# A change to a kernel

A Trainium2 kernel in raw Bass. Each change is traced through the code before it is run; then its result is given, and at the end why.

## The inputs

The reference program's inputs, by name, type and shape:

~~~text
L0_attn_x: float32 [1, 2048, 128]
L0_attn_W1: float32 [128, 512]
L0_attn_b1: float32 [512]
L0_attn_W2: float32 [128, 128]
L0_attn_b2: float32 [128]
L0_attn_gamma: float32 [128]
L0_attn_beta: float32 [128]
L0_ffn_w_gate: float32 [352, 128]
L0_ffn_w_up: float32 [352, 128]
L0_ffn_w_down: float32 [128, 352]
~~~

## The kernel

This version passes the check below.

~~~python
from contextlib import ExitStack
import concourse.bass as bass
from concourse import mybir
F32 = mybir.dt.float32
BF16 = mybir.dt.bfloat16
U32 = mybir.dt.uint32
ALU = mybir.AluOpType
ACT = mybir.ActivationFunctionType
AX_X = mybir.AxisListType.X
P = 128
EPS = 1e-5
BLOCK = 16
FP4_MAX = 6.0
SCALE_MIN = 1e-12
JUST_BELOW = 1.0 - 2.0 ** -22
EXPONENT = 0x7F800000
Q_TERMS = (0, 0, 1, 1, 0, 2)
K_TERMS = (0, 1, 0, 1, 2, 0)
WIDTHS = (512, 512, 512, 256, 256)
class Count:
    def __init__(self):
        self.n = 0
    def next(self):
        self.n += 1
        return self.n
def build(nc, x, W1, b1, W2, b2, gamma, beta, w_gate, w_up, w_down, out):
    _, S, D = x.shape
    FF = w_gate.shape[0]
    HD = 8
    CH = 512
    NCH = S // CH
    KT = S // P
    TPC = CH // P
    SLOTS = 8
    M = 4
    FEAT = 3
    PARTS = 5
    TERMS = len(Q_TERMS)
    RING = 3
    SB = 3
    LAG = 2
    WARM_UP = 8
    KEEP_WARM = {"y": 5, "xqT": 33, "gate": 2, "hqT": 28, "down": 2}
    FT = [(0, P), (P, P), (2 * P, FF - 2 * P)]
    NBF = FF // BLOCK
    NBD = D // BLOCK
    assert D == P and len(FT) == 3 and sum(WIDTHS) == S
    x_v = x[0].rearrange("(t p) d -> p t d", p=P)
    out_v = out[0].rearrange("(t p) d -> p t d", p=P)
    Q0 = [sum(WIDTHS[:c]) for c in range(len(WIDTHS))]
    STEPS = [(c, g, i) for c, w in enumerate(WIDTHS) for g in range(M * w // CH) for i in range(KT)]
    BEGIN = [STEPS.index((c, 0, 0)) for c in range(len(WIDTHS))] + [len(STEPS)]
    M_ORDER = (0, 2, 1, 3)
    def ms(c, g):
        per = CH // WIDTHS[c]
        return M_ORDER[g * per:(g + 1) * per]
    AV = [6 + c % 2 for c in range(len(WIDTHS))]
    def spare_bank(at):
        return 13 - AV[STEPS[at - LAG][0]] if at >= LAG else 7
    PREP_AT = {0: ("k", 3), 1: ("v", 1), 3: ("v", 2), 5: ("v", 3), 8: ("u", 0), 10: ("q", 1), 12: ("u", 1),
               14: ("q", 2), 16: ("u", 2), 18: ("q", 3), 20: ("u", 3), 25: ("w2", 0), 29: ("gate", 0),
               33: ("up", 0), 38: ("down", 0)}
    PAIR_BASE = [67, 97, 131, 161, 195, 213, 231]
    PAIR_JOBS = {0: ("y", 0), 5: ("xqT", 0), 6: ("gate", 0), 7: ("gate", 1), 8: ("up", 0), 9: ("up", 1),
                 14: ("hqT", 0), 15: ("hqT", 1), 16: ("down", 0)}
    JOB_AT = {at: (kind, i, None) for at, (kind, i) in PREP_AT.items()}
    for p, base in enumerate(PAIR_BASE):
        JOB_AT |= {base + d: (kind, i, p) for d, (kind, i) in PAIR_JOBS.items()}
    JOBS = [JOB_AT[at] for at in sorted(JOB_AT)]
    JOB_BANK = [spare_bank(at) for at in sorted(JOB_AT)]
    job_no = {job: k for k, job in enumerate(JOBS)}
    ACT_JOBS = [k for k, (kind, i, p) in enumerate(JOBS)
                if kind in ("k", "q", "v", "u") or (kind == "gate" and p is not None)]
    VEC_JOBS = [k for k in range(len(JOBS)) if k not in ACT_JOBS]
    LAST = len(PAIR_BASE)
    assert 2 * (LAST + 1) == KT
    def pair_chunk(p):
        return max(c for c in range(len(WIDTHS)) if Q0[c] <= 2 * p * P)
    with ExitStack() as ctx:
        def sb(name, shape, dt=F32):
            return ctx.enter_context(nc.sbuf_tensor(name, shape, dt))
        def sem(name):
            return ctx.enter_context(nc.semaphore(name))
        ps = ctx.enter_context(nc.psum_tensor("ps", [P, 8, CH], F32))
        ident = sb("ident", [P, P])
        mean_mat = sb("mean_mat", [P, P])
        ones_row = sb("ones_row", [1, P])
        minus_half = sb("minus_half", [P, 1])
        eps_col = sb("eps_col", [P, 1])
        zeros = sb("zeros", [P, CH], BF16)
        table_probe = sb("table_probe", [P, 1])
        x_sb = sb("x_sb", [P, KT, D])
        w1_sb = sb("w1_sb", [D, 4 * D])
        w1_qk = sb("w1_qk", [D, 2, D])
        b1_col = sb("b1_col", [P, 3])
        BV = 3 * 32
        b1v_rows = sb("b1v_rows", [BV, D])
        b1v_resid = sb("b1v_resid", [BV, D])
        b1v_parts = sb("b1v_parts", [BV, 3, D], BF16)
        ones_bf16 = sb("ones_bf16", [BV, P], BF16)
        w2_sb = sb("w2_sb", [D, D])
        b2_row = sb("b2_row", [1, D])
        gamma_col = sb("gamma_col", [P, 1])
        beta_col = sb("beta_col", [P, 1])
        beta_mat = sb("beta_mat", [P, P])
        w2_gamma = sb("w2_gamma", [D, D])
        w2_centred = sb("w2_centred", [D, D])
        y_bias = sb("y_bias", [P, D])
        wgate_n = sb("wgate_n", [P, 3, D])
        wup_n = sb("wup_n", [P, 3, D])
        wdown_n = sb("wdown_n", [P, FF])
        wgate_t = sb("wgate_t", [D, FF])
        wup_t = sb("wup_t", [D, FF])
        wdown_t = sb("wdown_t", [P, 3, D])
        xT = sb("xT", [D, S])
        feat = sb("feat", [P, FEAT, CH])
        parts = sb("parts", [P, PARTS, 3, CH], BF16)
        uT = sb("uT", [P, S])
        v_sb = sb("v_sb", [P, 2, TPC * D])
        v_pad = sb("v_pad", [P, KT, M, D])
        k_stack = sb("k_stack", [P, SLOTS, S], BF16)
        q_stack = sb("q_stack", [P, SLOTS, S], BF16)
        attn = sb("attn", [P, RING, 2, 2, CH])
        zu = sb("zu", [P, CH])
        class Rows:
            def __init__(self, buffers):
                (self.stats, self.mv, self.ve, self.rstd, self.amax, self.scale, self.rscale, self.x1p,
                 self.x1, self.xn, self.magic, self.gate, self.hqT, self.x2) = buffers
        shapes = {"stats": [P, 6], "mv": [P, 3, 2], "ve": [P, 1], "rstd": [P, 3], "amax": [P, NBF],
                  "scale": [P, NBF], "rscale": [P, NBF], "x1p": [P, D], "x1": [P, D],
                  "xn": [P, FF], "magic": [P, FF], "gate": [P, FF], "hqT": [P, 3, P], "x2": [P, D]}
        ROWS = [Rows([sb(f"{name}_{k}", shape) for name, shape in shapes.items()]) for k in "ab"]
        xqT = sb("xqT", [D, 2, P])
        TAIL_SMALL, TAIL_GATE, TAIL_UP = (6, 7), (0, 4), (1, 5)
        x_loaded = [sem(f"x_loaded{c}") for c in range(NCH)]
        zeros_ready, ident_ready, consts_ready = sem("zeros_ready"), sem("ident_ready"), sem("consts_ready")
        b1k_loaded, b1_loaded = sem("b1k_loaded"), sem("b1_loaded")
        b1v_loaded, b1v_ready = sem("b1v_loaded"), sem("b1v_ready")
        w1_loaded, w_loaded, w1_qk_ready = sem("w1_loaded"), sem("w_loaded"), sem("w1_qk_ready")
        head_mm, head_act = sem("head_mm"), sem("head_act")
        split_done = sem("split_done")
        stack_zeroed, stack_zeroed_early = sem("stack_zeroed"), sem("stack_zeroed_early")
        v_zeroed, v_zeroed_early, v_padded = sem("v_zeroed"), sem("v_zeroed_early"), sem("v_padded")
        stacked = [[sem(f"stacked{n}_{go}") for go in range(3 if n < 5 else 1)] for n in range(2 * NCH)]
        scores_ready, attn_ready = sem("scores_ready"), sem("attn_ready")
        av_done, av_taken = sem("av_done"), sem("av_taken")
        job_made, job_by_act, job_by_vec = sem("job_made"), sem("job_by_act"), sem("job_by_vec")
        w2_ready, wq_ready = sem("w2_ready"), sem("wq_ready")
        vec_order, pool_order = sem("vec_order"), sem("pool_order")
        var_ready, rstd_ready = sem("var_ready"), sem("rstd_ready")
        xq_ready, hq_ready = sem("xq_ready"), sem("hq_ready")
        tail_y, tail_xqT, tail_xqT_copied = sem("tail_y"), sem("tail_xqT"), sem("tail_xqT_copied")
        tail_gate, tail_silu, tail_up = sem("tail_gate"), sem("tail_silu"), sem("tail_up")
        tail_hqT, tail_hqT_copied, tail_down = sem("tail_hqT"), sem("tail_hqT_copied"), sem("tail_down")
        x2_ready, out_written = sem("x2_ready"), [sem(f"out_written{k}") for k in "ab"]
        HEAD = [("xT", 0, 0), ("xT", 1, 1), ("k", 0, 2), ("q", 0, 3), ("xT", 2, 4), ("k", 1, 5), ("xT", 3, 7),
                ("v", 0, 6), ("k", 2, 7)]
        head_last = {job[2]: n for n, job in enumerate(HEAD)}
        head_no = {job[:2]: n for n, job in enumerate(HEAD)}
        SPLITS = [("k", 0), ("q", 0), ("k", 1), ("k", 2), ("k", 3), ("q", 1), ("q", 2), ("q", 3)]
        split_no = {job: n for n, job in enumerate(SPLITS)}
        W_LOADS = 9
        block = ctx.enter_context(nc.Block())
        GOES = (slice(0, None, 4), slice(2, None, 4), slice(1, None, 2))
        GO_OF = (0, 2, 1, 2)
        def stack(eng, n, go):
            kind, c = SPLITS[n]
            to, terms = (k_stack, K_TERMS) if kind == "k" else (q_stack, Q_TERMS)
            for part in range(3):
                eng.wait_ge(split_done, 3 * n + part + 1)
                for t in (t for t in range(TERMS) if terms[t] == part):
                    eng.dma_start(to[t::8, GOES[go], c * CH:(c + 1) * CH],
                                  parts[GOES[go], n % PARTS, part, :]).then_inc(stacked[n][go], 16)
        def stack_all(eng, n):
            kind, c = SPLITS[n]
            to, terms = (k_stack, K_TERMS) if kind == "k" else (q_stack, Q_TERMS)
            for part in range(3):
                eng.wait_ge(split_done, 3 * n + part + 1)
                for t in (t for t in range(TERMS) if terms[t] == part):
                    eng.dma_start(to[t::8, :, c * CH:(c + 1) * CH],
                                  parts[:, n % PARTS, part, :]).then_inc(stacked[n][0], 16)
        def wait_stack(eng, n, go=0):
            eng.wait_ge(stacked[n][go], 16 * TERMS)
        @block.sync
        def _(sp):
            sp.dma_start(x_sb[:, 0:TPC, :], x_v[:, 0:TPC, :]).then_inc(x_loaded[0], 16)
            sp.dma_start(w1_sb[:, :], W1).then_inc(w1_loaded, 16)
            for c in range(1, NCH):
                tiles = slice(c * TPC, (c + 1) * TPC)
                sp.dma_start(x_sb[:, tiles, :], x_v[:, tiles, :]).then_inc(x_loaded[c], 16)
            sp.wait_ge(zeros_ready, 2)
            for part in range(3):
                sp.dma_start(b1v_rows[32 * part:32 * part + 1, :],
                             b1[D:2 * D].rearrange("(a n) -> a n", a=1)).then_inc(b1v_loaded, 16)
            sp.wait_ge(stack_zeroed_early, 1)
            stack(sp, split_no[("k", 0)], 0)
            sp.wait_ge(stack_zeroed, 1)
            for c in range(1, NCH):
                stack(sp, split_no[("k", c)], 0)
            sp.wait_ge(stack_zeroed, 2)
            for go in (1, 2):
                for c in range(NCH):
                    stack(sp, split_no[("k", c)], go)
            sp.wait_ge(stack_zeroed, 3)
            for c in range(1, NCH):
                stack_all(sp, split_no[("q", c)])
            for n in range(KT):
                sp.wait_ge(x2_ready, n + 1)
                sp.dma_start(out_v[:, n, :], ROWS[n % 2].x2[:, :]).then_inc(out_written[n % 2], 16)
            for k in range(2):
                sp.wait_ge(out_written[k], 16 * (KT // 2))
        @block.gpsimd
        def _(pool):
            order = Count()
            def link(ins):
                ins.then_inc(pool_order, 1)
                pool.wait_ge(pool_order, order.next())
            link(pool.memset(ident[:, :], 0.0))
            pool.affine_select(out=ident[:, :], in_=ident[:, :], compare_op=ALU.not_equal, fill=1.0,
                               base=0, pattern=[[-1, P]], channel_multiplier=1).then_inc(ident_ready, 1)
            with nc.allow_non_contiguous_dma(reason="biases onto partitions"):
                for i in (2, 1):
                    col = b1[(i + 1) * D:(i + 2) * D].rearrange("(h s d a) -> h d s a", h=2, d=HD, a=1)
                    for half in range(2):
                        pool.dma_start(b1_col[half * 64:half * 64 + 64, i:i + 1], col[half]).then_inc(
                            b1k_loaded if i == 2 else b1_loaded, 16)
                pool.dma_start(b1_col[:, 0:1], b1[0:D].rearrange("(p a) -> p a", a=1)).then_inc(b1_loaded, 16)
            k_slots = k_stack[:, :, :].rearrange("p (a m) n -> p a m n", m=M)
            q_slots = q_stack[:, :, :].rearrange("p (a m) n -> p a m n", m=M)
            def zero(to):
                return pool.memset(to, 0.0)
            for a in range(2):
                done = zero(k_slots[:, a, 0, CH:S])
            done.then_inc(stack_zeroed, 1)
            pool.memset(ones_row[:, :], 1.0)
            pool.memset(mean_mat[:, :], 1.0 / D)
            pool.memset(minus_half[:, :], -0.5)
            pool.memset(eps_col[:, :], EPS)
            pool.memset(beta_mat[:, :], 1.0).then_inc(consts_ready, 1)
            pool.wait_ge(stack_zeroed_early, 2)
            stack(pool, split_no[("q", 0)], 0)
            def pad_v(c):
                if c == 0:
                    pool.wait_ge(v_zeroed_early, 1)
                    pool.wait_ge(head_act, head_no[("v", 0)] + 1)
                else:
                    pool.wait_ge(v_zeroed, c)
                    pool.wait_ge(job_by_act, ACT_JOBS.index(job_no[("v", c, None)]) + 1)
                for m in range(M):
                    src = v_sb[:, c % 2, :].rearrange("p (t j n) -> p t j n", t=TPC, j=4)
                    to = v_pad[:, c * TPC:(c + 1) * TPC, m, :].rearrange("p t (j n) -> p t j n", j=4)
                    cols = slice(m * HD, (m + 1) * HD)
                    last = pool.tensor_copy(to[:, :, :, cols], src[:, :, :, cols])
                last.then_inc(v_padded, 1)
            pad_v(0)
            zero(v_pad[:, TPC:2 * TPC, :, :]).then_inc(v_zeroed, 1)
            pad_v(1)
            zero(v_pad[:, 2 * TPC:3 * TPC, :, :]).then_inc(v_zeroed, 1)
            pad_v(2)
            zero(v_pad[:, 3 * TPC:4 * TPC, :, :]).then_inc(v_zeroed, 1)
            pad_v(3)
            for a in range(2):
                for m in range(1, M):
                    zero(q_slots[:, a, m, 0:CH])
                    done = zero(k_slots[:, a, m, :])
            done.then_inc(stack_zeroed, 1)
            pool.wait_ge(stack_zeroed, 2)
            for go in (1, 2):
                stack(pool, split_no[("q", 0)], go)
            for s in range(SLOTS):
                done = zero(q_stack[:, s, CH:S])
            done.then_inc(stack_zeroed, 1)
            loads = [(w2_sb[:, :], W2), (gamma_col[:, :], gamma.rearrange("(p a) -> p a", a=1)),
                     (beta_col[:, :], beta.rearrange("(p a) -> p a", a=1)),
                     (b2_row[:, :], b2.rearrange("(a n) -> a n", a=1))]
            for to, w in ((wgate_n, w_gate), (wup_n, w_up)):
                loads += [(to[:, 0:2, :], w[0:2 * P, :].rearrange("(t p) d -> p t d", p=P)),
                          (to[0:FT[2][1], 2, :], w[2 * P:FF, :])]
            loads.append((wdown_n[:, :], w_down))
            assert len(loads) == W_LOADS
            with nc.allow_non_contiguous_dma(reason="gamma and beta onto partitions"):
                for to, frm in loads:
                    pool.dma_start(to, frm).then_inc(w_loaded, 16)
            var_no = Count()
            for p in range(LAST + 1):
                for which in range(3):
                    for r in ROWS:
                        pool.wait_ge(var_ready, var_no.next())
                        link(pool.tensor_tensor(r.ve[:, :], r.mv[:, which, 1:2], eps_col[:, :], ALU.add))
                        pool.tensor_tensor(r.rstd[:, which:which + 1], r.ve[:, :], minus_half[:, :],
                                           ALU.pow).then_inc(rstd_ready, 1)
        @block.tensor
        def _(pe):
            def mm(to, lhsT, rhs, start=True, stop=True):
                return pe.matmul(to, lhsT, rhs, start=start, stop=stop, skip_group_check=True)
            def project(bank, kind, c):
                w = {"u": w1_sb[:, 0:D], "q": w1_qk[:, 0, :], "k": w1_qk[:, 1, :]}[kind]
                return mm(ps[:, bank, :], w, xT[:, c * CH:(c + 1) * CH])
            def project_v(bank, c):
                for i in range(TPC):
                    to = ps[:, bank, i * P:(i + 1) * P]
                    t = (c * TPC + i) * P
                    mm(to, xT[:, t:t + P], w1_sb[:, D:2 * D], start=(i == 0), stop=False)
                return mm(ps[:, bank, :], ones_bf16[:, :],
                          b1v_parts[:, 0:1, :].broadcast_to([BV, TPC, D]), start=False)
            pe.wait_ge(zeros_ready, 1)
            for _ in range(WARM_UP):
                mm(ps[:, 7, :], zeros[:, 0:P], zeros[:, :])
            pe.wait_ge(ident_ready, 1)
            before = {}
            for n, (kind, c, bank) in enumerate(HEAD):
                if bank in before:
                    pe.wait_ge(head_act, before[bank] + 1)
                before[bank] = n
                if kind == "xT":
                    pe.wait_ge(x_loaded[c], 16)
                    for i in range(TPC):
                        last = pe.transpose(ps[:, bank, i * P:(i + 1) * P], x_sb[:, c * TPC + i, :], ident[:, :])
                else:
                    pe.wait_ge(head_act, head_no[("xT", c)] + 1)
                    if (kind, c) == ("k", 0):
                        pe.wait_ge(w1_qk_ready, 1)
                    if kind == "v":
                        pe.wait_ge(b1v_ready, 1)
                        last = project_v(bank, c)
                    else:
                        last = project(bank, kind, c)
                last.then_inc(head_mm, 1)
            def wait_stacked(c, g, i):
                n_k, n_q = split_no[("k", i // TPC)], split_no[("q", Q0[c] // CH)]
                if c == 0:
                    for go in sorted({GO_OF[m] for m in ms(c, g)} - {GO_OF[m] for e in range(g) for m in ms(c, e)}):
                        if i % TPC == 0:
                            wait_stack(pe, n_k, go)
                        if i == 0:
                            wait_stack(pe, n_q, go)
                elif g == i == 0 and Q0[c] % CH == 0:
                    wait_stack(pe, n_q)
            def scores(at):
                c, g, i = STEPS[at]
                w = WIDTHS[c]
                wait_stacked(c, g, i)
                for a in range(2):
                    n = 2 * at + a
                    bank = 2 * (n % SB)
                    if n >= SB:
                        pe.wait_ge(attn_ready, n - SB + 1)
                    else:
                        pe.wait_ge(head_act, max(head_last[bank], head_last[bank + 1]) + 1)
                    for k, m in enumerate(ms(c, g)):
                        for half in range(2):
                            rows = slice(64 * half, 64 * half + 64)
                            last = mm(ps[:, bank + half, k * w:(k + 1) * w],
                                      k_stack[rows, M * a + m, i * P:(i + 1) * P],
                                      q_stack[rows, M * a + m, Q0[c]:Q0[c] + w])
                    last.then_inc(scores_ready, 1)
            def times_v(at):
                c, g, i = STEPS[at]
                w = WIDTHS[c]
                pe.wait_ge(attn_ready, 2 * (at + 1))
                if c == g == 0 and i % TPC == 0:
                    pe.wait_ge(v_padded, i // TPC + 1)
                if g == i == 0:
                    wait_spare(AV[c], at + LAG)
                for k, m in enumerate(ms(c, g)):
                    for a in range(2):
                        for half in range(2):
                            cols = slice(32 * (2 * half + a), 32 * (2 * half + a) + 32)
                            last = mm(ps[cols, AV[c], 0:w], v_pad[:, i, m, cols],
                                      attn[:, at % RING, a, half, k * w:(k + 1) * w],
                                      start=(m == M_ORDER[0] and i == 0), stop=(m == M_ORDER[-1] and i == KT - 1))
                last.then_inc(av_done, 1)
            def wait_job(k):
                if k in ACT_JOBS:
                    pe.wait_ge(job_by_act, ACT_JOBS.index(k) + 1)
                else:
                    pe.wait_ge(job_by_vec, VEC_JOBS.index(k) + 1)
            def wait_spare(bank, at):
                ks = [k for k, (a, b) in enumerate(zip(sorted(JOB_AT), JOB_BANK)) if b == bank and a < at]
                if ks:
                    wait_job(ks[-1])
                else:
                    pe.wait_ge(head_act, head_last[bank] + 1)
            def job(at):
                kind, i, p = JOB_AT[at]
                k = job_no[(kind, i, p)]
                bank = JOB_BANK[k]
                if k:
                    wait_job(k - 1)
                else:
                    pe.wait_ge(head_act, head_last[bank] + 1)
                if at >= BEGIN[1] + LAG:
                    pe.wait_ge(av_taken, STEPS[at - LAG][0])
                if p is not None:
                    last = behind(kind, i, p, bank)
                elif kind in ("u", "q", "k"):
                    last = project(bank, kind, i)
                elif kind == "v":
                    last = project_v(bank, i)
                elif kind == "w2":
                    pe.wait_ge(consts_ready, 1)
                    pe.wait_ge(w2_ready, 1)
                    mm(ps[:, bank, 0:D], mean_mat[:, :], w2_gamma[:, :])
                    mm(ps[:, bank, D:2 * D], beta_mat[:, :], w2_sb[:, :], stop=False)
                    last = mm(ps[:, bank, D:2 * D], ones_row[:, :], b2_row[:, :], start=False)
                elif kind == "down":
                    pe.wait_ge(wq_ready, 3)
                    for t, (f0, fn) in enumerate(FT):
                        last = pe.transpose(ps[0:fn, bank, t * P:(t + 1) * P], wdown_n[:, f0:f0 + fn], ident[:, :])
                else:
                    pe.wait_ge(wq_ready, 1 if kind == "gate" else 2)
                    src = wgate_n if kind == "gate" else wup_n
                    for t, (f0, fn) in enumerate(FT):
                        last = pe.transpose(ps[:, bank, f0:f0 + fn], src[0:fn, t, :], ident[0:fn, 0:fn])
                last.then_inc(job_made, 1)
            def y_of(tile, small, off):
                c = pair_chunk(tile // 2)
                z = zu[:, tile * P - Q0[c]:(tile + 1) * P - Q0[c]]
                pe.transpose(ps[:, small, off:off + P], z, ident[:, :])
                return mm(ps[:, small, off + P:off + 2 * P], z, w2_centred[:, :])
            def hqT_of(r, bank):
                for t, (f0, fn) in enumerate(FT):
                    last = pe.transpose(ps[0:fn, bank, t * P:(t + 1) * P], r.xn[:, f0:f0 + fn], ident[:, :])
                return last
            def down_of(r, small, off):
                for t, (f0, fn) in enumerate(FT):
                    last = mm(ps[:, small, off:off + D], r.hqT[0:fn, t, :], wdown_t[0:fn, t, :],
                              start=(t == 0), stop=(t == 2))
                return last
            def behind(kind, i, p, bank):
                if kind == "y":
                    y_of(2 * p, bank, 0)
                    return y_of(2 * p + 1, bank, 2 * P)
                if kind == "xqT":
                    pe.wait_ge(xq_ready, 2 * p + 2)
                    pe.transpose(ps[:, bank, 0:P], ROWS[0].xn[:, 0:D], ident[:, :])
                    return pe.transpose(ps[:, bank, P:2 * P], ROWS[1].xn[:, 0:D], ident[:, :])
                if kind == "gate":
                    return mm(ps[:, bank, 0:FF], xqT[:, i, :], wgate_t[:, :])
                if kind == "up":
                    return mm(ps[:, bank, 0:FF], xqT[:, i, :], wup_t[:, :])
                if kind == "hqT":
                    pe.wait_ge(hq_ready, 2 * p + i + 1)
                    return hqT_of(ROWS[i], bank)
                down_of(ROWS[0], bank, 0)
                return down_of(ROWS[1], bank, P)
            for at in range(len(STEPS)):
                scores(at)
                if at >= LAG:
                    times_v(at - LAG)
                if at in JOB_AT:
                    job(at)
            for at in range(len(STEPS) - LAG, len(STEPS)):
                times_v(at)
            def keep_warm(piece):
                for _ in range(KEEP_WARM.get(piece, 0)):
                    mm(ps[:, 2, :], zeros[:, 0:P], zeros[:, :])
            keep_warm("y")
            pe.wait_ge(av_taken, len(WIDTHS))
            for i in range(2):
                y_of(2 * LAST + i, TAIL_SMALL[i], 0).then_inc(tail_y, 1)
            keep_warm("xqT")
            for i, r in enumerate(ROWS):
                pe.wait_ge(xq_ready, 2 * LAST + i + 1)
                pe.transpose(ps[:, TAIL_SMALL[i], 0:P], r.xn[:, 0:D], ident[:, :]).then_inc(tail_xqT, 1)
            keep_warm("gate")
            for i in range(2):
                pe.wait_ge(tail_xqT_copied, i + 1)
                mm(ps[:, TAIL_GATE[i], 0:FF], xqT[:, i, :], wgate_t[:, :]).then_inc(tail_gate, 1)
            for i in range(2):
                mm(ps[:, TAIL_UP[i], 0:FF], xqT[:, i, :], wup_t[:, :]).then_inc(tail_up, 1)
            keep_warm("hqT")
            for i, r in enumerate(ROWS):
                pe.wait_ge(hq_ready, 2 * LAST + i + 1)
                hqT_of(r, TAIL_GATE[i]).then_inc(tail_hqT, 1)
            keep_warm("down")
            for i, r in enumerate(ROWS):
                pe.wait_ge(tail_hqT_copied, i + 1)
                down_of(r, TAIL_SMALL[i], 0).then_inc(tail_down, 1)
        @block.scalar
        def _(act):
            def silu(to, frm, **kw):
                return act.activation(to, frm, ACT.Silu, **kw)
            act.wait_ge(zeros_ready, 1)
            silu(table_probe[:, :], zeros[:, 0:1])
            def project(kind, c, bank):
                if kind == "v":
                    if c >= 2:
                        act.wait_ge(v_padded, c - 1)
                    return silu(v_sb[:, c % 2, :], ps[:, bank, :])
                if kind == "u":
                    return silu(uT[:, c * CH:(c + 1) * CH], ps[:, bank, :], bias=b1_col[:, 0:1])
                n = split_no[(kind, c)]
                if n >= FEAT:
                    act.wait_ge(split_done, 3 * (n - FEAT + 1))
                return silu(feat[:, n % FEAT, :], ps[:, bank, :],
                            bias=b1_col[:, 1:2] if kind == "q" else b1_col[:, 2:3])
            for n, (kind, c, bank) in enumerate(HEAD):
                act.wait_ge(head_mm, n + 1)
                if kind == "xT":
                    last = act.activation(xT[:, c * CH:(c + 1) * CH], ps[:, bank, :], ACT.Copy)
                else:
                    if (kind, c) == ("k", 0):
                        act.wait_ge(b1k_loaded, 32)
                    elif (kind, c) == ("q", 0):
                        act.wait_ge(b1_loaded, 48)
                    last = project(kind, c, bank)
                last.then_inc(head_act, 1)
            def job(at):
                kind, i, p = JOB_AT[at]
                k = job_no[(kind, i, p)]
                if k not in ACT_JOBS:
                    return
                act.wait_ge(job_made, k + 1)
                if p is None:
                    project(kind, i, JOB_BANK[k]).then_inc(job_by_act, 1)
                else:
                    silu(ROWS[i].gate[:, :], ps[:, JOB_BANK[k], 0:FF]).then_inc(job_by_act, 1)
            for at in range(len(STEPS)):
                for a in range(2):
                    n = 2 * at + a
                    act.wait_ge(scores_ready, n + 1)
                    if a == 0 and at >= RING:
                        act.wait_ge(av_done, at - RING + 1)
                    b = 2 * (n % SB)
                    silu(attn[:, at % RING, a, :, :], ps[:, b:b + 2, :]).then_inc(attn_ready, 1)
                    if a == 0 and at - 1 in JOB_AT:
                        job(at - 1)
            for i in range(2):
                act.wait_ge(tail_xqT, i + 1)
                act.activation(xqT[:, i, :], ps[:, TAIL_SMALL[i], 0:P], ACT.Copy).then_inc(tail_xqT_copied, 1)
            for i, r in enumerate(ROWS):
                act.wait_ge(tail_gate, i + 1)
                silu(r.gate[:, :], ps[:, TAIL_GATE[i], 0:FF]).then_inc(tail_silu, 1)
            for i, r in enumerate(ROWS):
                act.wait_ge(tail_hqT, i + 1)
                fn = FT[2][1]
                act.activation(r.hqT[:, 0:2, :].rearrange("p t n -> p (t n)"), ps[:, TAIL_GATE[i], 0:2 * P], ACT.Copy)
                act.activation(r.hqT[0:fn, 2, :], ps[0:fn, TAIL_GATE[i], 2 * P:3 * P], ACT.Copy).then_inc(
                    tail_hqT_copied, 1)
        @block.vector
        def _(dve):
            order = Count()
            rstd_no = Count()
            def link(ins):
                ins.then_inc(vec_order, 1)
                dve.wait_ge(vec_order, order.next())
            def wait_made(kind, i, p):
                k = job_no[(kind, i, p)]
                dve.wait_ge(job_made, k + 1)
                return JOB_BANK[k]
            def wait_taken(kind, i, p):
                dve.wait_ge(job_by_vec, VEC_JOBS.index(job_no[(kind, i, p)]) + 1)
            def split(kind, c):
                n = split_no[(kind, c)]
                if (kind, c) in head_no:
                    dve.wait_ge(head_act, head_no[(kind, c)] + 1)
                else:
                    dve.wait_ge(job_by_act, ACT_JOBS.index(job_no[(kind, c, None)]) + 1)
                if n >= PARTS:
                    for go in range(3):
                        wait_stack(dve, n - PARTS, go)
                f, p = feat[:, n % FEAT, :], parts[:, n % PARTS, :, :]
                dve.tensor_copy(p[:, 0, :], f).then_inc(split_done, 1)
                dve.wait_ge(split_done, 3 * n + 1)
                link(dve.tensor_tensor(f, f, p[:, 0, :], ALU.subtract))
                dve.tensor_copy(p[:, 1, :], f).then_inc(split_done, 1)
                dve.wait_ge(split_done, 3 * n + 2)
                dve.tensor_tensor(p[:, 2, :], f, p[:, 1, :], ALU.subtract).then_inc(split_done, 1)
            class Blocks:
                def __init__(self, src, dst, nparts, nb, r):
                    def wide(t):
                        return t.unsqueeze(2).broadcast_to([nparts, nb, BLOCK])
                    self.src, self.dst = src, dst
                    self.amax, self.scale = r.amax[0:nparts, 0:nb], r.scale[0:nparts, 0:nb]
                    self.rscale = r.rscale[0:nparts, 0:nb]
                    self.wide_scale, self.wide_rscale = wide(self.scale), wide(self.rscale)
                    self.xn, self.magic = r.xn[0:nparts, 0:nb * BLOCK], r.magic[0:nparts, 0:nb * BLOCK]
                    self.xn_blocks = self.xn.rearrange("p (b k) -> p b k", k=BLOCK)
                    self.step_before = None
            def fp4(tensors, done=None):
                def each(op):
                    for t in tensors:
                        if t.step_before is not None:
                            dve.wait_ge(vec_order, t.step_before)
                        op(t).then_inc(vec_order, 1)
                        t.step_before = order.next()
                each(lambda t: dve.tensor_reduce(t.amax, t.src, AX_X, ALU.max, apply_absolute_value=True))
                each(lambda t: dve.tensor_scalar(t.scale, t.amax, 1.0 / FP4_MAX, SCALE_MIN, ALU.mult, ALU.max))
                each(lambda t: dve.reciprocal(t.rscale, t.scale))
                each(lambda t: dve.scalar_tensor_tensor(out=t.xn_blocks, in0=t.src, scalar=JUST_BELOW,
                                                        in1=t.wide_rscale, op0=ALU.mult, op1=ALU.mult))
                each(lambda t: dve.tensor_scalar(t.magic.bitcast(U32), t.xn.bitcast(U32), EXPONENT, None,
                                                 ALU.bitwise_and))
                each(lambda t: dve.tensor_scalar(t.magic, t.magic, 1.0, 1.5 * 2.0 ** 22, ALU.max, ALU.mult))
                each(lambda t: dve.tensor_tensor(t.xn, t.xn, t.magic, ALU.add))
                each(lambda t: dve.tensor_tensor(t.xn, t.xn, t.magic, ALU.subtract))
                for t in tensors:
                    dve.wait_ge(vec_order, t.step_before)
                    last = dve.tensor_tensor(t.dst, t.xn_blocks, t.wide_scale, ALU.mult)
                    if done is not None:
                        last.then_inc(done, 1)
                return last
            def take_av(c):
                w = WIDTHS[c]
                dve.wait_ge(av_done, BEGIN[c + 1])
                for p in range(LAST):
                    if pair_chunk(p) == c - 1:
                        dve.wait_ge(job_made, job_no[("y", 0, p)] + 1)
                dve.scalar_tensor_tensor(out=zu[:, 0:w], in0=ps[:, AV[c], 0:w], scalar=1.0 / S,
                                         in1=uT[:, Q0[c]:Q0[c] + w], op0=ALU.mult, op1=ALU.mult).then_inc(av_taken, 1)
            def statistics(src, which, r):
                dve.bn_stats(r.stats[:, :], src)
                dve.drain()
                dve.bn_aggr(r.mv[:, which, :], r.stats[:, :]).then_inc(var_ready, 1)
            def normalise(src, to, which, r):
                return dve.tensor_scalar(to, src, r.mv[:, which, 0:1], r.rstd[:, which:which + 1],
                                         ALU.subtract, ALU.mult)
            def y_plus_x(r, y, tile):
                dve.wait_ge(rstd_ready, rstd_no.next())
                return dve.scalar_tensor_tensor(out=r.x1p[:, :], in0=y, scalar=r.rstd[:, 0:1],
                                                in1=x_sb[:, tile, :], op0=ALU.mult, op1=ALU.add)
            def quantised_x():
                tensors = []
                for r in ROWS:
                    dve.wait_ge(rstd_ready, rstd_no.next())
                    link(normalise(r.x1p[:, :], r.x1[:, :], 1, r))
                    tensors.append(Blocks(r.x1[:, :].rearrange("p (b k) -> p b k", k=BLOCK),
                                          r.xn[:, 0:D].rearrange("p (b k) -> p b k", k=BLOCK), P, NBD, r))
                fp4(tensors, xq_ready)
            def quantised_h():
                fp4([Blocks(r.gate[:, :].rearrange("p (b k) -> p b k", k=BLOCK),
                            r.xn[:, :].rearrange("p (b k) -> p b k", k=BLOCK), P, NBF, r) for r in ROWS], hq_ready)
            def finish(p):
                for i, r in enumerate(ROWS):
                    dve.wait_ge(rstd_ready, rstd_no.next())
                    if p:
                        dve.wait_ge(out_written[i], 16 * p)
                    normalise(r.x1p[:, :], r.x2[:, :], 2, r).then_inc(x2_ready, 1)
            def to_quantised_x(p):
                bank = wait_made("y", 0, p)
                for i, r in enumerate(ROWS):
                    statistics(ps[:, bank, 2 * i * P:(2 * i + 1) * P], 0, r)
                link(y_plus_x(ROWS[0], ps[:, bank, P:2 * P], 2 * p))
                y_plus_x(ROWS[1], ps[:, bank, 3 * P:4 * P], 2 * p + 1).then_inc(job_by_vec, 1)
                statistics(ROWS[0].x1p[:, :], 1, ROWS[0])
                wait_taken("y", 0, p)
                statistics(ROWS[1].x1p[:, :], 1, ROWS[1])
                quantised_x()
            def copy_xqT(p):
                bank = wait_made("xqT", 0, p)
                dve.tensor_copy(xqT[:, :, :].rearrange("d i n -> d (i n)"), ps[:, bank, 0:2 * P]).then_inc(job_by_vec, 1)
            def to_quantised_h(p):
                for i, r in enumerate(ROWS):
                    bank = wait_made("up", i, p)
                    dve.wait_ge(job_by_act, ACT_JOBS.index(job_no[("gate", i, p)]) + 1)
                    dve.tensor_tensor(r.gate[:, :], r.gate[:, :], ps[:, bank, 0:FF], ALU.mult).then_inc(job_by_vec, 1)
                wait_taken("up", 1, p)
                quantised_h()
            def copy_hqT(p):
                fn = FT[2][1]
                for i, r in enumerate(ROWS):
                    bank = wait_made("hqT", i, p)
                    dve.tensor_copy(r.hqT[:, 0:2, :].rearrange("p t n -> p (t n)"), ps[:, bank, 0:2 * P])
                    dve.tensor_copy(r.hqT[0:fn, 2, :], ps[0:fn, bank, 2 * P:3 * P]).then_inc(job_by_vec, 1)
            def to_out(p):
                bank = wait_made("down", 0, p)
                link(dve.tensor_tensor(ROWS[0].x1p[:, :], ps[:, bank, 0:D], ROWS[0].x1[:, :], ALU.add))
                dve.tensor_tensor(ROWS[1].x1p[:, :], ps[:, bank, D:2 * D], ROWS[1].x1[:, :],
                                  ALU.add).then_inc(job_by_vec, 1)
                statistics(ROWS[0].x1p[:, :], 2, ROWS[0])
                wait_taken("down", 0, p)
                statistics(ROWS[1].x1p[:, :], 2, ROWS[1])
                finish(p)
            k_slots = k_stack[:, :, :].rearrange("p (a m) n -> p a m n", m=M)
            q_slots = q_stack[:, :, :].rearrange("p (a m) n -> p a m n", m=M)
            dve.memset(zeros[:, :], 0.0).then_inc(zeros_ready, 1)
            dve.memset(b1v_rows[:, :], 0.0).then_inc(zeros_ready, 1)
            dve.memset(ones_bf16[:, :], 1.0)
            dve.memset(k_slots[:, 0, 0, 0:CH], 0.0)
            dve.memset(k_slots[:, 1, 0, 0:CH], 0.0).then_inc(stack_zeroed_early, 1)
            dve.memset(q_slots[:, 0, 0, 0:CH], 0.0)
            dve.memset(q_slots[:, 1, 0, 0:CH], 0.0).then_inc(stack_zeroed_early, 1)
            dve.memset(v_pad[:, 0:TPC, :, :], 0.0).then_inc(v_zeroed_early, 1)
            dve.wait_ge(w1_loaded, 16)
            for i in (1, 0):
                src = w1_sb[:, (2 + i) * D:(3 + i) * D].rearrange("k (h s d) -> k h d s", h=2, d=HD)
                for half in range(2):
                    to = w1_qk[:, i, half * 64:half * 64 + 64].rearrange("k (d s) -> k d s", d=HD)
                    last = dve.tensor_copy(to, src[:, half, :, :])
            last.then_inc(w1_qk_ready, 1)
            dve.wait_ge(b1v_loaded, 3 * 16)
            link(dve.tensor_copy(b1v_parts[:, 0, :], b1v_rows[:, :]))
            link(dve.tensor_tensor(b1v_resid[:, :], b1v_rows[:, :], b1v_parts[:, 0, :], ALU.subtract))
            link(dve.tensor_copy(b1v_parts[:, 1, :], b1v_resid[:, :]))
            link(dve.tensor_tensor(b1v_parts[:, 2, :], b1v_resid[:, :], b1v_parts[:, 1, :], ALU.subtract))
            dve.tensor_copy(b1v_parts[32:33, 0, :], b1v_parts[32:33, 1, :])
            dve.tensor_copy(b1v_parts[64:65, 0, :], b1v_parts[64:65, 2, :]).then_inc(b1v_ready, 1)
            for job in SPLITS[0:5]:
                split(*job)
            dve.wait_ge(w_loaded, 16 * W_LOADS)
            dve.wait_ge(consts_ready, 1)
            dve.tensor_scalar(w2_gamma[:, :], w2_sb[:, :], gamma_col[:, 0:1], None, ALU.mult)
            dve.tensor_scalar(beta_mat[:, :], beta_mat[:, :], beta_col[:, 0:1], None, ALU.mult).then_inc(w2_ready, 1)
            def quantise_rows(w):
                blocks = w[:, 0:2, :].rearrange("p t (b k) -> p (t b) k", k=BLOCK)
                link(fp4([Blocks(blocks, blocks, P, 2 * NBD, ROWS[0])]))
                fn = FT[2][1]
                blocks = w[0:fn, 2, :].rearrange("p (b k) -> p b k", k=BLOCK)
                fp4([Blocks(blocks, blocks, fn, NBD, ROWS[0])], wq_ready)
            quantise_rows(wgate_n)
            split("q", 1)
            quantise_rows(wup_n)
            split("q", 2)
            split("q", 3)
            blocks = wdown_n[:, :].rearrange("p (b k) -> p b k", k=BLOCK)
            fp4([Blocks(blocks, blocks, P, NBF, ROWS[0])], wq_ready)
            bank = wait_made("w2", 0, None)
            dve.tensor_tensor(w2_centred[:, :], w2_gamma[:, :], ps[:, bank, 0:D], ALU.subtract)
            dve.tensor_copy(y_bias[:, :], ps[:, bank, D:2 * D]).then_inc(job_by_vec, 1)
            wait_taken("w2", 0, None)
            dve.tensor_tensor(x_sb[:, :, :], x_sb[:, :, :], y_bias[:, :].unsqueeze(1).broadcast_to([P, KT, D]),
                              ALU.add)
            bank = wait_made("gate", 0, None)
            dve.tensor_copy(wgate_t[:, :], ps[:, bank, 0:FF]).then_inc(job_by_vec, 1)
            bank = wait_made("up", 0, None)
            dve.tensor_copy(wup_t[:, :], ps[:, bank, 0:FF]).then_inc(job_by_vec, 1)
            bank = wait_made("down", 0, None)
            dve.tensor_copy(wdown_t[:, 0:2, :].rearrange("p t n -> p (t n)"), ps[:, bank, 0:2 * P])
            fn = FT[2][1]
            dve.tensor_copy(wdown_t[0:fn, 2, :], ps[0:fn, bank, 2 * P:3 * P]).then_inc(job_by_vec, 1)
            for at in range(BEGIN[1], len(STEPS)):
                if at - LAG in BEGIN:
                    take_av(BEGIN.index(at - LAG) - 1)
                for p, base in enumerate(PAIR_BASE):
                    if at == base:
                        to_quantised_x(p)
                    elif at == base + 5:
                        copy_xqT(p)
                    elif at == base + 9:
                        to_quantised_h(p)
                    elif at == base + 15:
                        copy_hqT(p)
                    elif at == base + 16:
                        to_out(p)
            take_av(len(WIDTHS) - 1)
            for i, r in enumerate(ROWS):
                dve.wait_ge(tail_y, i + 1)
                statistics(ps[:, TAIL_SMALL[i], 0:P], 0, r)
            for i, r in enumerate(ROWS):
                link(y_plus_x(r, ps[:, TAIL_SMALL[i], P:2 * P], 2 * LAST + i))
                statistics(r.x1p[:, :], 1, r)
            quantised_x()
            for i, r in enumerate(ROWS):
                dve.wait_ge(tail_silu, i + 1)
                dve.wait_ge(tail_up, i + 1)
                link(dve.tensor_tensor(r.gate[:, :], r.gate[:, :], ps[:, TAIL_UP[i], 0:FF], ALU.mult))
            quantised_h()
            for i, r in enumerate(ROWS):
                dve.wait_ge(tail_down, i + 1)
                link(dve.tensor_tensor(r.x1p[:, :], ps[:, TAIL_SMALL[i], 0:D], r.x1[:, :], ALU.add))
                statistics(r.x1p[:, :], 2, r)
            finish(LAST)
_INS = ["L0_attn_x", "L0_attn_W1", "L0_attn_b1", "L0_attn_W2", "L0_attn_b2", "L0_attn_gamma", "L0_attn_beta",
        "L0_ffn_w_gate", "L0_ffn_w_up", "L0_ffn_w_down"]
def kernel(**inputs):
    import numpy as np
    import concourse.bacc as bacc
    from concourse.bass_utils import run_bass_kernel_spmd
    nc = bacc.Bacc("TRN2", target_bir_lowering=False, num_devices=1)
    arrays, args = {}, []
    for name in _INS:
        a = np.ascontiguousarray(inputs[name])
        arrays[f"in_{name}"] = a
        args.append(nc.dram_tensor(f"in_{name}", a.shape, mybir.dt.from_np(a.dtype), kind="ExternalInput").ap())
    shape = inputs["L0_attn_x"].shape
    out = nc.dram_tensor("out", shape, F32, kind="ExternalOutput").ap()
    build(nc, *args, out)
    r = run_bass_kernel_spmd(nc, [arrays], core_ids=[0])
    return r.results[0]["out"]
~~~

## The check

Each version is built for the chip and then run in the instruction-level simulator with its race detector on. The run must end, and the outputs must be finite and agree with the reference within bounds. A version can fail by a data race, a semaphore race, a deadlock, NaN or inf, wrong values, a read of memory that it has not written, or a refusal by the build. The simulator fills memory that was never written with NaN and refuses most reads of bytes that still belong to an earlier tile.

## Change 1, to the kernel above

~~~diff
--- before.py
+++ after.py
@@ -16,7 +16,7 @@
 EXPONENT = 0x7F800000
 Q_TERMS = (0, 0, 1, 1, 0, 2)
 K_TERMS = (0, 1, 0, 1, 2, 0)
-WIDTHS = (512, 512, 512, 256, 256)
+WIDTHS = (256,) * 8
 class Count:
     def __init__(self):
         self.n = 0
@@ -58,9 +58,9 @@
     def spare_bank(at):
         return 13 - AV[STEPS[at - LAG][0]] if at >= LAG else 7
     PREP_AT = {0: ("k", 3), 1: ("v", 1), 3: ("v", 2), 5: ("v", 3), 8: ("u", 0), 10: ("q", 1), 12: ("u", 1),
-               14: ("q", 2), 16: ("u", 2), 18: ("q", 3), 20: ("u", 3), 25: ("w2", 0), 29: ("gate", 0),
-               33: ("up", 0), 38: ("down", 0)}
-    PAIR_BASE = [67, 97, 131, 161, 195, 213, 231]
+               14: ("q", 2), 16: ("u", 2), 18: ("q", 3), 20: ("u", 3), 25: ("w2", 0), 28: ("gate", 0),
+               30: ("up", 0), 38: ("down", 0)}
+    PAIR_BASE = [45, 68, 100, 132, 164, 196, 228]
     PAIR_JOBS = {0: ("y", 0), 5: ("xqT", 0), 6: ("gate", 0), 7: ("gate", 1), 8: ("up", 0), 9: ("up", 1),
                  14: ("hqT", 0), 15: ("hqT", 1), 16: ("down", 0)}
     JOB_AT = {at: (kind, i, None) for at, (kind, i) in PREP_AT.items()}
@@ -141,7 +141,7 @@
         split_done = sem("split_done")
         stack_zeroed, stack_zeroed_early = sem("stack_zeroed"), sem("stack_zeroed_early")
         v_zeroed, v_zeroed_early, v_padded = sem("v_zeroed"), sem("v_zeroed_early"), sem("v_padded")
-        stacked = [[sem(f"stacked{n}_{go}") for go in range(3 if n < 5 else 1)] for n in range(2 * NCH)]
+        stacked = [[sem(f"stacked{n}_{go}") for go in range(2 if n < 5 else 1)] for n in range(2 * NCH)]
         scores_ready, attn_ready = sem("scores_ready"), sem("attn_ready")
         av_done, av_taken = sem("av_done"), sem("av_taken")
         job_made, job_by_act, job_by_vec = sem("job_made"), sem("job_by_act"), sem("job_by_vec")
@@ -161,8 +161,8 @@
         split_no = {job: n for n, job in enumerate(SPLITS)}
         W_LOADS = 9
         block = ctx.enter_context(nc.Block())
-        GOES = (slice(0, None, 4), slice(2, None, 4), slice(1, None, 2))
-        GO_OF = (0, 2, 1, 2)
+        GOES = (slice(0, None, 2), slice(1, None, 2))
+        GO_OF = (0, 1, 0, 1)
         def stack(eng, n, go):
             kind, c = SPLITS[n]
             to, terms = (k_stack, K_TERMS) if kind == "k" else (q_stack, Q_TERMS)
@@ -198,7 +198,7 @@
             for c in range(1, NCH):
                 stack(sp, split_no[("k", c)], 0)
             sp.wait_ge(stack_zeroed, 2)
-            for go in (1, 2):
+            for go in (1,):
                 for c in range(NCH):
                     stack(sp, split_no[("k", c)], go)
             sp.wait_ge(stack_zeroed, 3)
@@ -230,7 +230,7 @@
             def zero(to):
                 return pool.memset(to, 0.0)
             for a in range(2):
-                done = zero(k_slots[:, a, 0, CH:S])
+                done = zero(k_slots[:, a, 0:M:2, CH:S])
             done.then_inc(stack_zeroed, 1)
             pool.memset(ones_row[:, :], 1.0)
             pool.memset(mean_mat[:, :], 1.0 / D)
@@ -260,12 +260,12 @@
             zero(v_pad[:, 3 * TPC:4 * TPC, :, :]).then_inc(v_zeroed, 1)
             pad_v(3)
             for a in range(2):
-                for m in range(1, M):
+                for m in (1, 3):
                     zero(q_slots[:, a, m, 0:CH])
                     done = zero(k_slots[:, a, m, :])
             done.then_inc(stack_zeroed, 1)
             pool.wait_ge(stack_zeroed, 2)
-            for go in (1, 2):
+            for go in (1,):
                 stack(pool, split_no[("q", 0)], go)
             for s in range(SLOTS):
                 done = zero(q_stack[:, s, CH:S])
@@ -558,7 +558,7 @@
                 else:
                     dve.wait_ge(job_by_act, ACT_JOBS.index(job_no[(kind, c, None)]) + 1)
                 if n >= PARTS:
-                    for go in range(3):
+                    for go in range(2):
                         wait_stack(dve, n - PARTS, go)
                 f, p = feat[:, n % FEAT, :], parts[:, n % PARTS, :, :]
                 dve.tensor_copy(p[:, 0, :], f).then_inc(split_done, 1)
@@ -677,10 +677,10 @@
             dve.memset(zeros[:, :], 0.0).then_inc(zeros_ready, 1)
             dve.memset(b1v_rows[:, :], 0.0).then_inc(zeros_ready, 1)
             dve.memset(ones_bf16[:, :], 1.0)
-            dve.memset(k_slots[:, 0, 0, 0:CH], 0.0)
-            dve.memset(k_slots[:, 1, 0, 0:CH], 0.0).then_inc(stack_zeroed_early, 1)
-            dve.memset(q_slots[:, 0, 0, 0:CH], 0.0)
-            dve.memset(q_slots[:, 1, 0, 0:CH], 0.0).then_inc(stack_zeroed_early, 1)
+            dve.memset(k_slots[:, 0, 0:M:2, 0:CH], 0.0)
+            dve.memset(k_slots[:, 1, 0:M:2, 0:CH], 0.0).then_inc(stack_zeroed_early, 1)
+            dve.memset(q_slots[:, 0, 0:M:2, 0:CH], 0.0)
+            dve.memset(q_slots[:, 1, 0:M:2, 0:CH], 0.0).then_inc(stack_zeroed_early, 1)
             dve.memset(v_pad[:, 0:TPC, :, :], 0.0).then_inc(v_zeroed_early, 1)
             dve.wait_ge(w1_loaded, 16)
             for i in (1, 0):
~~~

### Trace

1. The diff, hunk by hunk.
 - `WIDTHS` becomes eight chunks of 256. This alters `STEPS`, `BEGIN`, `AV`, `Q0` and `ms`.
 - `PREP_AT`: `gate` moves 29→28 and `up` 33→30, while `down` stays at 38. `PAIR_BASE` becomes 45, 68, 100, 132, 164, 196, 228.
 - `stacked`: two semaphores instead of three for n < 5.
 - `GOES`/`GO_OF`: two goes, even slots then odd slots.
 - The sync loop over later goes becomes `(1,)`.
 - gpsimd's first zeroing covers m = 0, 2 of `k_slots`, columns CH:S.
 - gpsimd's later zeroing covers m = 1, 3 only, and its later `q` goes become `(1,)`.
 - `split` waits for two goes.
 - The vector memsets cover m = 0, 2 of `k_slots` and `q_slots`, columns 0:CH.

2. Derived tables. Each chunk has M·w/CH = 4·256/512 = 2 groups of 16 steps, so 32 steps a chunk and 8·32 = 256 in all, the same total as before (3·64 + 2·32). `BEGIN` = 0, 32, 64, ..., 224, 256. `AV` = 6, 7, 6, 7, and so on. `ms(c, 0)` = (0, 2) and `ms(c, 1)` = (1, 3). `sum(WIDTHS) == S` holds at 2048, and `2 * (LAST + 1) == KT` holds as 16. The last pair ends at 228 + 16 = 244, inside 256, and no two job keys coincide (45 to 61, 68 to 84, ...).

3. Do the new goes address the right slots? `to[t::8, GOES[go], ...]` with go 0 is 16 partitions by slots 0, 2, 4, 6. The source `parts[0::2]` is 64 partitions in the order 8·i + s with s = 0, 2, 4, 6. The element orders agree. Slot M·a + m with m in {0, 2} is even for both a, so `GO_OF` = (0, 1, 0, 1) matches. The shapes are 16×4×512 against 64×512, the same form the old go 2 used. Closed.

4. Is every zeroing ahead of its DMA? `k` go 0, c = 0 waits `stack_zeroed_early` 1, raised after the two vector memsets over m = 0, 2, columns 0:512. `q` go 0 waits value 2. `k` go 0, c = 1..3 waits `stack_zeroed` 1, raised by the widened gpsimd memsets. Go 1 waits `stack_zeroed` 2, after m = 1, 3. `stack_all` waits 3. Slot m = 2 columns 0:CH is no longer zeroed on gpsimd but is zeroed on vector, so the DMA for it is not overwritten later. Every slot row is written exactly once before its DMA.

5. Does the tensor engine wait for the right go? At c = 0, g = 0 the set is {0}: `wait_stack(pe, n_k, 0)` at i = 0, 4, 8, 12 and the `q` wait at i = 0. At g = 1 the set is {1} − {0} = {1}, from step 16. For c = 1, Q0 = 256 and `Q0[c] % CH` is 256, so no wait, but `q` chunk 0 was fully awaited at steps 0 and 16. At c = 2, step 64, it awaits `q` 1 with go 0, which exists. No index past a list of length one occurs.

6. Can step 16 hang now that go 1 is needed at 16? Go 1 needs `stack_zeroed` 2, which follows `pad_v(3)` on gpsimd, which needs job `("v", 3)` at step 5, evacuated by ACT in its step 6. ACT's `v` jobs wait `v_padded` 1 and 2, which come from earlier jobs. Sync also needs splits 2 to 4, and `k` 3 is job 0. All of it precedes step 16.

7. Jobs 25, 28, 30. Job 28 runs `wait_job(k - 1)`, the `w2` job, `job_by_vec` ≥ 1. Vector reaches that increment after quantising the weights and splitting `q` 1, 2, 3, whose jobs are at 10, 14, 18; the stack DMAs those splits await do not need a tensor step past 18. Job 30 waits for `gate`, `job_by_vec` ≥ 2, which vector posts after adding `y_bias`. The guard `if at >= BEGIN[1] + LAG` is 34, so 25, 28 and 30 skip it. These pass. Step 34 then runs `times_v(32)`, whose `wait_spare(7, 34)` needs `up` taken, `job_by_vec` ≥ 3; vector posts that too.

8. Job 38, which did not move. `at >= BEGIN[1] + LAG` is now 38 ≥ 34, where before it was 38 ≥ 66, false. So the line `pe.wait_ge(av_taken, STEPS[at - LAG][0])` runs: STEPS[36] has c = 1, hence `av_taken` ≥ 1. The wait is before the transposes and before `last.then_inc(job_made, 1)`. The bank is 13 − AV[1] = 6, the accumulator of chunk 0, so the wait really guards data.

9. Who raises `av_taken`? Only `take_av`, on vector. Its first call is in `for at in range(BEGIN[1], len(STEPS))`, at at = 34, with chunk 0. In vector's program order, before that loop stands `bank = wait_made("down", 0, None)`, which is `dve.wait_ge(job_made, k + 1)` with k the `down` job. Jobs in order are k3, v1, v2, v3, u0, q1, u1, q2, u2, q3, u3, w2, gate, up, down, so k = 14 and the wait is for `job_made` ≥ 15. The jobs before it give 14; the fifteenth increment comes from job 38 itself.

10. Can either side get past? The tensor engine stands at `av_taken` ≥ 1 with the value 0, having made 14 jobs. Vector stands at `job_made` ≥ 15 with the value 14, before its first `take_av`. Nothing else increments either semaphore. ACT then stops for want of scores from step 39. The Trainium skill, on hangs, names an unsatisfiable set of semaphore waits as a usual kernel-level cause, and here the set is a two-engine cycle.

11. Could an earlier fault be met first? The wide memsets are plain bf16 SBUF writes on engines that already do them, strided over slots, with an ordinary step within the row. Banks through step 38: jobs up to 30 sit in bank 7 while chunk 0 accumulates in 6, and chunk 1 enters 7 only after `up` is taken. No race shows before the stop.

12. Weighing. The stacking changes close on their waits. The cycle between job 38's `av_taken` wait and vector's `wait_made("down", 0, None)` is in fixed program order on both queues and holds on every schedule. The forecast is a hang at step 38.

Verdict before the run: it deadlocks (chance of passing: 2 in 100).

### Result

The version deadlocked.

~~~text
DeadlockException: Deadlock detected!
simulate(): machine quiescent with 21 timeline(s) still parked — deadlock:
  core 0 I-1321: parked on SemWait { wait: SyncWait { sync_type: semaphore, id: 138, ant_name: Some("av_taken"), wait_mode: sem_ge_imm, wait_value: Some(1), wait_reg: None }, receive_overhead_ns: 12 }
  core 0 I-165: parked on SemWait { wait: SyncWait { sync_type: semaphore, id: 159, ant_name: Some("x2_ready"), wait_mode: sem_ge_imm, wait_value: Some(1), wait_reg: None }, receive_overhead_ns: 0 }
  core 0 I-290: parked on SemWait { wait: SyncWait { sync_type: semaphore, id: 146, ant_name: Some("var_ready"), wait_mode: sem_ge_imm, wait_value: Some(1), wait_reg: None }, receive_overhead_ns: 35 }
[cut]
~~~

## Trying a fix

Steps 8 to 10 found it: I-1321's `av_taken` wait value 1 is job 38's guard, I-290's `var_ready` and I-165's `x2_ready` wait downstream; the rest is cut. The `down` job must precede step 34, after `up`; moving it keeps the guard.

~~~diff
--- before.py
+++ after.py
@@ -60,5 +60,5 @@
     PREP_AT = {0: ("k", 3), 1: ("v", 1), 3: ("v", 2), 5: ("v", 3), 8: ("u", 0), 10: ("q", 1), 12: ("u", 1),
                14: ("q", 2), 16: ("u", 2), 18: ("q", 3), 20: ("u", 3), 25: ("w2", 0), 28: ("gate", 0),
-               30: ("up", 0), 38: ("down", 0)}
+               30: ("up", 0), 32: ("down", 0)}
     PAIR_BASE = [45, 68, 100, 132, 164, 196, 228]
     PAIR_JOBS = {0: ("y", 0), 5: ("xqT", 0), 6: ("gate", 0), 7: ("gate", 1), 8: ("up", 0), 9: ("up", 1),
~~~

At 32 the guard threshold 34 is not reached, so `job_made` can reach 15 and vector enters `take_av`. The bank becomes 7, free beside chunk 0's bank 6; `times_v(32)` at step 34 then waits for `job_by_vec` 4. Pair jobs from 45 onward each follow their chunk's `take_av`. The remaining risk is a race or bank clash in the new pair timetable that the deadlock hid; tracing the waits found none. Chance of passing: 91 in 100.

The patched version passed the check.

The run confirms that the cycle is gone and that the unchanged hunks and pair timetable pass with it; the patched version was not run on a chip. The patch cures the fault and gives up only the place of `down` at step 38. "must precede step 34" is too strong: vector could instead call `take_av(0)` before `wait_made("down", 0, None)`, which was not run.

## Why change 1 failed

The rule, which follows from the code, is that a wait needs an increment that does not depend, directly or through another engine's waits, on anything queued behind that wait. Before the change the same lines were safe because `BEGIN[1]` was 64, and 38 < 66 skipped the guard. In bank 7 the `down` job no longer writes where chunk 0 accumulates, so no guard is lost.

On a chip. The failing version would hang too (not run): the debugging page lists unsatisfiable semaphore waits among causes of hangs.

The trace in hindsight. The forecast was right. Steps 8 to 10 decided it, and they hold on a recount; the printed `av_taken` wait confirms the tensor side. Vector's wait for `job_made` 15 is not among the printed lines; it rests on vector's program order, and the pass with `down` at 32 agrees. Steps 3 to 6 cleared the two-go stacking, and those hunks stay unchanged in the patched version, which passed. Step 7 cleared `w2`, `gate` and `up` at 25, 28 and 30; the patched version keeps those places, and its pass agrees. The trace named no second fault, and the run showed none.

To carry over. When chunk widths or step numbers change, recompute for every scheduled job whether a guard such as `at >= BEGIN[1] + LAG` now turns a wait on. Then check that the engine which raises that semaphore does not first wait, directly or through another engine, for that job or for anything queued behind it.
